# A change to a kernel

A Trainium2 kernel in raw Bass for eight cores. Each change is traced through the code before it is run; then its result is given, and at the end why.

## The inputs

From the reference program:

~~~python
kernel_name = 'mk_macaron_d1_jaxref_2048_0d897a'
~~~

The reference program's inputs, by name, type and shape, before any split over the cores:

~~~text
L0_attn_hidden_states: float32 [4, 4096, 2048]
L0_attn_Wc: float32 [2048, 1024]
L0_attn_bc: float32 [1024]
L0_attn_Wq: float32 [1024, 1024]
L0_attn_bq: float32 [1024]
L0_attn_Wk: float32 [1024, 1024]
L0_attn_bk: float32 [1024]
L0_attn_Wv: float32 [1024, 1024]
L0_attn_bv: float32 [1024]
L0_attn_rel_bias: float32 [257]
L0_attn_Wd: float32 [1024, 2048]
L0_attn_bd: float32 [2048]
L0_ffn_gate_weight: float32 [8, 2048]
L0_ffn_gate_w: float32 [8, 1408, 2048]
L0_ffn_up_w: float32 [8, 1408, 2048]
L0_ffn_down_w: float32 [8, 2048, 1408]
L0_ffn_sh_gate_w: float32 [2816, 2048]
L0_ffn_sh_up_w: float32 [2816, 2048]
L0_ffn_sh_down_w: float32 [2048, 2816]
~~~

## The kernel

This version passes the check below. Parts that the changes do not touch are left out, as marked.

~~~python
import contextlib
import numpy as np
import concourse.bass as bass
import concourse.mybir as mybir
from concourse.bass_core_rust import IndirectOffsetOnAxis
from concourse.bass_utils import run_bass_kernel_spmd
F32 = mybir.dt.float32
BF16 = mybir.dt.bfloat16
I32 = mybir.dt.int32
U8 = mybir.dt.uint8
AF = mybir.ActivationFunctionType
ALU = mybir.AluOpType
AX = mybir.AxisListType.X
NCORES = 8
H = 2048
HC = 1024
KT = H // 128
JC = HC // 128
TOK = 2048
# ... lines 20 to 25 left out
UNIT = 128
NUG = 5
NDR = 3
class Job:
    pass
class Plan:
    def __init__(self, levels, order, loaders):
        self.levels = levels
        self.row0, self.slot0, row, slot = [], [], 0, 0
        for u, c in levels:
            self.row0.append(row)
            self.slot0.append(slot)
            row, slot = row + u * c * UNIT, slot + c
        self.nslot, self.rows = slot, row
# ... lines 40 to 60 stand in the diff
        j.nq = (m + 3) // 4
        j.G0, j.c0, j.d0, j.D0, j.half, j.eg, j.oc, j.xc = (self.G, self.c, self.d, self.D, self.half, self.eg,
                                                             self.oc, self.xc)
        self.G += j.ng * j.nf
        self.D += 4 * m
        if kind == "S":
            self.half, self.xc = self.half + 4, self.xc + 8
        else:
            self.eg, self.oc = self.eg + 4 * m, self.oc + 4 * j.nq
        for k in range(j.nf):
            self.ug_load.append(self.count(loader + "u", self.c + k, NUG) + (j, k))
# ... lines 72 to 90 stand in the diff
def consts():
    c = np.zeros((128, CST_N), np.float32)
    p = np.arange(128)
# ... lines 94 to 103 left out
RT_CONST, RT_LOGITS, RT_SHIFTED, RT_PREFIX, RT_ROWS, RT_SLOTS = 1, 5, 6, 7, 8, 9
N_CAST = 8 * 15
def cast_chunk(g, D, sems, i):
    if i >= 3:
        g.wait_ge(sems[i % 3], 16 * (i // 3))
    e, r = i // 15, i % 15
    nm, k = ("UG", r) if r < 11 else ("DD", r - 11)
    cols = 2048 if nm == "UG" else 1408
# ... lines 112 to 124 stand in the diff
        nc, pfx = self.nc, self.pfx
        with contextlib.ExitStack() as st:
            def sb(name, shape, dt, **kw):
# ... lines 128 to 134 stand in the diff
            self.xt = sb("xt", [128, 2 * H], F32)
            self.big1, self.big2 = self.xt[:, 0:1024], self.xt[:, H:H + 1024]
            self.hs = sb("hs", [128, 4 * H], BF16)
            self.silu_t = sb("silu", [128, 2 * 512], F32)
# ... lines 139 to 145 stand in the diff
            self.MS = self.L
            self.s1 = sb("s1", [128, 128], F32)
            self.s2 = sb("s2", [128, 128], F32)
            self.selb = sb("selb", [128, 128], BF16)
            self.tot = self.P
# ... lines 151 to 161 stand in the diff
                block.gpsimd(self.pool)
                block.sync(self.sp)
                block.tensor(self.pe)
                block.scalar(self.act)
                block.vector(self.dve)
# ... lines 167 to 172 stand in the diff
        return self.wd[:, (c % NDR) * 5632:(c % NDR + 1) * 5632]
    def load_ug(self, q, job, j):
        c = job.c0 + j
        if c >= NUG:
            _, _, pj, k = self.plan.ug_load[c - NUG]
            q.wait_ge(self.s["ug"], pj.G0 + pj.ng * (k + 1))
        sem = self.s[self.plan.ug_load[c][0]]
        if job.kind == "S":
            q.dma_start(self.ugslot(c).rearrange("p (a b) -> p a b", a=2),
                        self.D["UG"][8 + j // 11, j % 11].rearrange("p (a b) -> p a b", a=2)).then_inc(sem, 16)
        else:
            self.load_expert_chunk(q, job, "UG", 11, j, 4096, 2, self.ugslot(c), sem)
    def load_d(self, q, job, i):
        c = job.d0 + i
        if c >= NDR:
            _, _, pj, k = self.plan.d_load[c - NDR]
            if pj.kind == "R":
                q.wait_ge(self.s["dn"], pj.D0 + pj.m * (k + 1))
            elif k % 2 == 0:
                q.wait_ge(self.s["hf"], pj.half + k // 2 + 1)
            else:
                q.wait_ge(self.s["dn"], pj.D0 + 8 * (k // 2 + 1))
        sem = self.s[self.plan.d_load[c][0]]
        if job.kind == "S":
            q.dma_start(self.dslot(c).rearrange("p (a b) -> p a b", a=4),
                        self.D["DD"][8 + i % 2, i // 2].rearrange("p (a b) -> p a b", a=4)).then_inc(sem, 16)
        else:
            self.load_expert_chunk(q, job, "DD", 4, i, 5632, 4, self.dslot(c), sem)
    def load_expert_chunk(self, q, job, nm, per, i, cols, split, slot, sem):
        if job.loader == "p":
# ... lines 203 to 206 left out
            src = w.rearrange("e c p f -> (e c p f)")[bass.ds(off, size)]
            q.dma_start(slot.rearrange("p (a b) -> p a b", a=split),
                        src.rearrange("(p a b) -> p a b", p=128, a=split)).then_inc(sem, 16)
            q.free_register(q.get_value_cache().lookup(off * 4).val)
        else:
# ... lines 212 to 215 left out
            src = w.rearrange("e c p f -> (e c p f)").bitcast(U8)[bass.ds(off, size)]
            q.dma_start(slot.bitcast(U8), src.rearrange("(p f) -> p f", p=128)).then_inc(sem, 16)
        q.free_register(off.val)
    def load_head(self, q, job):
        if job.kind == "R":
# ... lines 221 to 249 stand in the diff
            for x in range(4):
                g.wait_ge(s["os%d" % x], 16 * len(range(x, self.plan.oc, 4)))
        if t >= 2:
            g.wait_ge(s["cmb"], t - 1)
        for x in range(2):
# ... lines 255 to 258 left out
            ).then_inc(s["hl%d" % k], 16)
    def pool(self, g):
        with g.register(self.pfx + "goff") as self.roff, g.register(self.pfx + "ge0") as e0, \
                g.register(self.pfx + "ge1") as e1:
            self.rexp = (e0, e1)
# ... lines 264 to 310 stand in the diff
                    ).then_inc(s["xs%d" % (n % 2)], 16)
    def sp_base(self, q, t):
# ... lines 313 to 322 stand in the diff
        s = self.s
        q.wait_ge(s["cmb"], t + 1)
        q.dma_start(self.DST[t * 128:(t + 1) * 128, :],
                    self.xt[:, (t % 2) * H:(t % 2 + 1) * H]).then_inc(s["co%d" % (t % 2)], 16)
    def sp(self, q):
        with q.register(self.pfx + "soff") as roff, q.register(self.pfx + "se0") as e0, \
                q.register(self.pfx + "se1") as e1:
            self.roff, self.rexp = roff, (e0, e1)
            self.sp_main(q)
# ... lines 332 to 370 stand in the diff
                    self.load_d(q, job, i)
# ... lines 372 to 379 stand in the diff
            self.sp_sum(q, t)
# ... lines 381 to 399 stand in the diff
        s = self.s
        t.wait_ge(s["re"], 2)
        t.matmul(self.DB[3][:, 128:256], self.cbf[:, 0:128], self.selb[:], start=True, stop=True)
        t.matmul(self.DB[3][:, 256:384], self.cbf[:, 128:256], self.selb[:],
                 start=True, stop=True).then_inc(s["pm"], 1)
    def pe_ug(self, t, job, j):
        s = self.s
        c = job.c0 + j
        w = self.ugslot(c)
        sem, n, _, _ = self.plan.ug_load[c]
        t.wait_ge(s[sem], n)
# ... lines 411 to 420 stand in the diff
                t.matmul(self.GB[G % 2][:, 0:N], w[:, 2048 + k * 128:2048 + (k + 1) * 128], h[:, k, :],
                         start=(k == 0), stop=(k == KT - 1))
            for k in range(KT):
                i = t.matmul(self.UB[G % 2][:, 0:N], w[:, k * 128:(k + 1) * 128], h[:, k, :],
                             start=(k == 0), stop=(k == KT - 1))
            i.then_inc(s["ug"], 1)
    def pe_down_free(self, t, D):
        s = self.s
        if D >= 4:
            first_r, first_s1 = self.S0.D0 + 32, self.S1.D0
            if D - 4 < first_r:
                t.wait_ge(s["evs"], D - 3)
            elif D - 4 < first_s1:
                t.wait_ge(s["evr"], D - 4 - first_r + 1)
            else:
                t.wait_ge(s["evs"], D - 4 - first_s1 + 32 + 1)
    def pe_down_s(self, t, job):
        s = self.s
        for hc in range(4):
            for quad in range(2):
                for half in range(2):
                    c = job.d0 + 2 * hc + half
                    w = self.dslot(c)
                    sem, n, _, _ = self.plan.d_load[c]
                    t.wait_ge(s[sem], n)
                    for ct in range(4):
                        D = job.D0 + 8 * hc + 4 * quad + ct
                        if half == 0:
                            self.pe_down_free(t, D)
                            if D == 0:
                                t.wait_ge(s["rt"], RT_PREFIX)
                        for f in range(11):
                            fk = half * 11 + f
                            if hc == 0 and quad == 0 and ct == 0:
                                t.wait_ge(s["act"], job.G0 + 2 * (fk + 1) - 1)
                            if hc == 0 and quad == 1 and ct == 0 and fk == 0:
                                t.wait_ge(s["act"], job.G0 + 44)
                            a0 = fk * 1024 + quad * 512 + ct * 128
                            i = t.matmul(self.DB[ct][:], self.actb[:, a0:a0 + 128], w[:, f * 512:(f + 1) * 512],
# ... lines 460 to 465 stand in the diff
        s = self.s
        for hc in range(4):
            c = job.d0 + hc
            w = self.dslot(c)
            sem, n, _, _ = self.plan.d_load[c]
            t.wait_ge(s[sem], n)
            for ct in range(job.m):
                D = job.D0 + job.m * hc + ct
                self.pe_down_free(t, D)
                if hc == 0 and ct == 4:
                    t.wait_ge(s["act"], job.G0 + 22)
                for f in range(11):
                    if hc == 0 and ct == 0:
                        t.wait_ge(s["act"], job.G0 + job.ng * f + 1)
                    a0 = f * 1024 + ct * 128
# ... lines 481 to 500 stand in the diff
                self.pe_down_r(t, job)
    def act_x(self, a, tt):
        a.dma_start(self.xt[:, (tt % 2) * H:(tt % 2 + 1) * H],
                    self.SRC[tt * 128:(tt + 1) * 128, :]).then_inc(self.s["xin%d" % (tt % 2)], 16)
    def act_rstd(self, a, tt):
        s = self.s
        sb = (tt % 2) * 32
        st = self.stats
        a.wait_ge(s["lns"], tt + 1)
        a.activation(st[:, sb + 27:sb + 28], st[:, sb + 25:sb + 26], AF.Ln, bias=self.ceps[:, 0:1],
                     scale=1.0).then_inc(s["lnv"], 1)
# ... lines 512 to 517 stand in the diff
        a.dma_start(self.D["SHST"][tt * 128:(tt + 1) * 128, :],
                    self.hs[:, (tt % 4) * H:(tt % 4 + 1) * H]).then_inc(s["st%d" % (tt % 4)], 16)
        if tt + 2 < 16:
            self.act_x(a, tt + 2)
    def act_silu(self, a, job, j, g):
        s = self.s
        G = job.G0 + j * job.ng + g
        N = min(512, job.T - 512 * g)
        a.wait_ge(s["ug"], G + 1)
        if G >= 2:
            a.wait_ge(s["act"], G - 1)
        a.activation(self.silu_t[:, (G % 2) * 512:(G % 2) * 512 + N], self.GB[G % 2][:, 0:N],
                     AF.Silu).then_inc(s["silu"], 1)
    def act_down_s(self, a, job):
        s = self.s
        for k in range(8):
            n = job.xc + k
            hc, row = k // 2, job.row + 512 * (k % 2)
            a.wait_ge(s["evs"], 4 * (n + 1))
            a.dma_start(self.DST[row:row + 512, hc * 512:(hc + 1) * 512].rearrange("(c p) h -> p c h", p=128),
                        self.xt[:, (n % 2) * H:(n % 2 + 1) * H].rearrange("p (c h) -> p c h", c=4)
                        ).then_inc(s["ys%d" % (n % 2)], 16)
    def act_down_r(self, a, job):
# ... lines 541 to 547 stand in the diff
                m = min(4, job.m - 4 * quad)
                ob = self.hs[:, (o % 4) * H:(o % 4) * H + m * 512]
                if o >= 4:
                    a.wait_ge(s["os%d" % (o % 4)], 16 * (o // 4))
                for ct in range(m):
                    g = job.m * hc + 4 * quad + ct
                    D = job.D0 + g
                    a.wait_ge(s["dn"], D + 1)
                    a.copy(ob[:, ct * 512:(ct + 1) * 512], self.DB[D % 4][:]).then_inc(s["evr"], 1)
                a.wait_ge(s["evr"], job.eg + g + 1)
                row = job.row + 512 * quad
# ... lines 559 to 561 left out
    def act(self, a):
# ... lines 563 to 565 left out
        a.wait_ge(s["rt"], RT_CONST)
        for tt in range(8):
# ... lines 568 to 581 stand in the diff
            if job.kind == "S":
                self.act_down_s(a, job)
            else:
                self.act_down_r(a, job)
    def chained(self, v, inst):
        self.vc += 1
        inst.then_inc(self.s["vch"], 1)
        v.wait_ge(self.s["vch"], self.vc)
    def dve_stats(self, v, tt):
        s = self.s
# ... lines 592 to 598 stand in the diff
            i = v.bn_stats(st[:, sb + 6 * k:sb + 6 * k + 6],
                           self.xt[:, x * H + k * 512:x * H + (k + 1) * 512])
            self.chained(v, i)
        v.bn_aggr(st[:, sb + 24:sb + 26], st[:, sb:sb + 24]).then_inc(s["lns"], 1)
    def dve_norm(self, v, tt):
        s = self.s
        x = tt % 2
# ... lines 606 to 619 stand in the diff
        N = min(512, job.T - 512 * g)
        v.wait_ge(s["silu"], G + 1)
        v.wait_ge(s["ug"], G + 1)
        if j == 0 and g == 0 and job.n > 0:
            v.wait_ge(s["dn"], job.D0)
        a0 = j * 1024 + g * 512
        v.tensor_tensor(self.actb[:, a0:a0 + N], self.UB[G % 2][:, 0:N],
                        self.silu_t[:, (G % 2) * 512:(G % 2) * 512 + N], ALU.mult).then_inc(s["act"], 1)
    def dve_down_s(self, v, job):
# ... lines 629 to 647 stand in the diff
                self.chained(v, i)
            else:
                i.then_inc(s["cmb"], 1)
    def route_1(self, v):
        s = self.s
        L3 = self.L[:].rearrange("p (t e) -> p t e", e=8)
        v.wait_ge(s["rt"], RT_LOGITS)
        self.chained(v, v.reduce_max(self.sm[:, 0:16], L3, axis=AX))
        v.tensor_tensor(L3, L3, self.sm[:, 0:16].unsqueeze(2).to_broadcast([128, 16, 8]),
                        ALU.subtract).then_inc(s["rt"], 1)
    def route_2(self, v):
        s, sm, P = self.s, self.sm, self.P
        P3 = P[:].rearrange("p (t e) -> p t e", e=8)
        P4 = P[:].rearrange("p (t g x) -> p t g x", g=4, x=2)
        v.wait_ge(s["re"], 1)
# ... lines 663 to 667 left out
        mine = gm.unsqueeze(3).to_broadcast([128, 16, 4, 4])
# ... lines 669 to 671 left out
        lo = self.cst[:, C_LO4:C_LO4 + 16].rearrange("p (g x) -> p g x", g=4).unsqueeze(1) \
# ... lines 673 to 679 left out
        self.chained(v, v.reduce_sum(gr, b1, axis=AX))
# ... lines 681 to 683 left out
    def route_3(self, v):
        M3 = self.MS[:].rearrange("p (t e) -> p t e", e=8)
        mine = M3.unsqueeze(3).to_broadcast([128, 16, 8, 8])
        other = M3.unsqueeze(2).to_broadcast([128, 16, 8, 8])
        lo = self.cst[:, C_LO8:C_LO8 + 64].rearrange("p (g x) -> p g x", g=8).unsqueeze(1) \
# ... lines 689 to 696 left out
        self.chained(v, v.reduce_sum(A3, b1, axis=AX))
# ... lines 698 to 705 left out
        v.tensor_tensor(self.selb[:], self.s1[:], self.s2[:], ALU.add).then_inc(s["re"], 1)
    def route_5(self, v):
        s, sm = self.s, self.sm
# ... lines 709 to 712 left out
        v.tensor_copy(self.R_[:], self.DB[3][:, 128:256]).then_inc(s["rt"], 1)
        src = tot
        for d, dst in ((1, A), (2, B), (4, A), (8, B)):
            self.chained(v, v.tensor_copy(dst[:, 0:8 * d], src[:, 0:8 * d]))
            self.chained(v, v.tensor_tensor(dst[:, 8 * d:128], src[:, 8 * d:128], src[:, 0:128 - 8 * d], ALU.add))
            src = dst
# ... lines 719 to 727 left out
    def route_level(self, v, lv):
        sm = self.sm
        size, count = self.plan.levels[lv]
# ... lines 731 to 764 left out
    def route_slots(self, v, lv):
        s = self.s
        size, count = self.plan.levels[lv]
# ... lines 768 to 784 left out
            v.tensor_copy(self.eidi[:, 0:n], self.eidf[:, 0:n]).then_inc(s["rt"], 1)
    def route_rows_start(self, v):
        sm = self.sm
        T, prev = sm[:, 200:208], sm[:, 208:216]
# ... lines 789 to 793 left out
    def route_rows(self, v, lv):
        sm = self.sm
        T, prev, nb, t1 = (sm[:, 200 + 8 * k:208 + 8 * k] for k in range(4))
# ... lines 797 to 799 left out
        rows = 128.0 * self.plan.levels[lv][0]
        here, after = self.lv_cols(lv), self.lv_cols(lv + 1)
# ... lines 802 to 817 left out
        v.tensor_copy(self.posi[:], self.posf[:]).then_inc(self.s["rt"], 1)
# ... lines 819 to 841 left out
    def dve(self, v):
        s = self.s
        self.vc = 0
        v.memset(self.ceps[:], EPS).then_inc(s["rt"], 1)
        self.dve_stats(v, 0)
# ... lines 847 to 870 stand in the diff
    def __init__(self, nc, pfx, SRC, DST, WAP, EYE, BT, D, cast_sems):
        self.nc, self.pfx = nc, pfx
        self.SRC, self.DST, self.WAP, self.EYE, self.BT = SRC, DST, WAP, EYE, BT
        self.D, self.cast_sems = D, cast_sems
    def run(self, sem_stack):
        nc, pfx = self.nc, self.pfx
        outer = contextlib.ExitStack()
        with outer:
            def sb(st, name, shape, dt, **kw):
                return st.enter_context(nc.sbuf_tensor(pfx + name, shape, dt, **kw))
            self.s = {n: sem_stack.enter_context(nc.semaphore(pfx + n)) for n in self.SEMS}
# ... lines 882 to 902 left out
                self.hT = sb(st, "hT", [128, KT * TOK], BF16, side="right")
                self.stats = sb(st, "stats", [128, 16], F32, side="right")
# ... lines 905 to 944 left out
    def pool1(self, g):
# ... lines 946 to 949 left out
        for nm, buf in (("bc", self.bcs), ("bk", self.bks), ("bv", self.bvs)):
            g.dma_start(buf[:], self.WAP[nm].rearrange("(j p) -> p j", p=128),
                        allow_slow_non_contiguous=True).then_inc(s["const"], 16)
        g.dma_start(self.bqs[:], self.WAP["bq"].rearrange("(j p) -> p j", p=128),
                    allow_slow_non_contiguous=True).then_inc(s["bq"], 16)
# ... lines 955 to 961 left out
        for tt in range(16):
# ... lines 963 to 970 left out
        for tt in range(16):
# ... lines 972 to 996 left out
        st = self.stats
        a.wait_ge(s["cvec"], 1)
        for tt in range(16):
# ... lines 1000 to 1028 left out
        st = self.stats
# ... lines 1030 to 1035 left out
        for tt in range(16):
# ... lines 1037 to 1056 left out
        for n, buf in zip("qkv", self.wqkv):
# ... lines 1058 to 1093 left out
        for tt in range(16):
# ... lines 1095 to 1108 left out
    def pe3(self, t):
        s = self.s
        for w in range(NWIN):
            for jc in range(JC):
                V = w * JC + jc
# ... lines 1114 to 1157 left out
        for tt in range(16):
# ... lines 1159 to 1188 left out
    def dve3(self, v):
        s = self.s
        for it in range(64):
            V, hh, sl = it // 2, it % 2, it % 2
            w, jc, hb = V // JC, V % JC, hh * 64
# ... lines 1194 to 1214 left out
        for tt in range(16):
            xs = tt % 2
            v.wait_ge(s["x%d" % xs], 16 * (8 + tt // 2 + 1))
# ... lines 1218 to 1222 left out
def build_program():
    nc = bass.Bass("TRN2", target_bir_lowering=False)
    X = nc.dram_tensor("x", [TOK, H], F32, kind="ExternalInput").ap()
    Y = nc.dram_tensor("y", [TOK, H], F32, kind="ExternalOutput").ap()
    X1 = nc.dram_tensor("x1", [TOK, H], F32, kind="Internal").ap()
    X2 = nc.dram_tensor("x2", [TOK, H], F32, kind="Internal").ap()
    EYE = nc.dram_tensor("eye", [128, 128], F32, kind="ExternalInput").ap()
    D = {"GW": nc.dram_tensor("gwT", [H, 8], F32, kind="ExternalInput").ap(),
         "CST": nc.dram_tensor("cst", [128, CST_N], F32, kind="ExternalInput").ap(),
         "UG": nc.dram_tensor("ug", [10, 11, 128, 4096], F32, kind="ExternalInput").ap(),
# ... lines 1233 to 1241 stand in the diff
        ("Wd", [HC, H]), ("bc", [HC]), ("bq", [HC]), ("bk", [HC]), ("bv", [HC]),
        ("bd", [H]))}
# ... lines 1244 to 1252 stand in the diff
    parts = [w.reshape(n, 11, 128, KT, 128).transpose(0, 1, 4, 3, 2).reshape(n, 11, 128, 2048) for w in (up, gate)]
    return np.ascontiguousarray(np.concatenate(parts, axis=3))
# ... lines 1255 to 1258 left out
def kernel(**inputs):
# ... lines 1260 to 1264 left out
    up = np.concatenate([get("up_w"), get("sh_up_w").reshape(2, F, H)], axis=0)
    gate = np.concatenate([get("gate_w"), get("sh_gate_w").reshape(2, F, H)], axis=0)
    down = np.concatenate([get("down_w"), get("sh_down_w").reshape(H, 2, F).transpose(1, 0, 2)], axis=0)
    com = {
# ... lines 1269 to 1275 stand in the diff
        "Wq": np.ascontiguousarray(np.asarray(inputs["L0_attn_Wq"], dtype=f32)),
        "Wk": np.ascontiguousarray(np.asarray(inputs["L0_attn_Wk"], dtype=f32)),
        "Wv": np.ascontiguousarray(np.asarray(inputs["L0_attn_Wv"], dtype=f32)),
        "Wd": np.ascontiguousarray(np.asarray(inputs["L0_attn_Wd"], dtype=f32)),
# ... lines 1280 to 1296 left out
~~~

## The check

Each version is built for the chip and then run in the instruction-level simulator with its race detector on. The run must end, and the outputs must be finite and agree with the reference within bounds. A version can fail by a data race, a semaphore race, a deadlock, NaN or inf, wrong values, a read of memory that it has not written, or a refusal by the build. The simulator fills memory that was never written with NaN and refuses most reads of bytes that still belong to an earlier tile.

## Change 1, to the kernel above

~~~diff
--- before.py
+++ after.py
@@ -40,21 +40,21 @@
         self.jobs, self.ug_load, self.d_load = [], [], []
         self.G = self.c = self.d = self.D = self.half = self.eg = self.oc = self.xc = 0
         self.counts = {}
-        self.tcount, self.tuser = [1, 1, 2], [None, None, None]
-        self.add("S", 8, 0, None, loaders[0], (0, 1), first=True)
+        self.tile = -8
+        self.add("S", 8, 0, None, loaders[0])
         done = [0] * len(levels)
         for u in order:
             lv = [x[0] for x in levels].index(u)
             i = done[lv]
             done[lv] += 1
-            prev = self.jobs[-1].bufs
-            bufs = (0, 1) if u > 4 else ((2,) if 2 not in prev else ((0,) if 0 not in prev else (1,)))
-            self.add("R", u, self.row0[lv] + i * u * UNIT, self.slot0[lv] + i, loaders[1], bufs)
-        self.add("S", 8, 1024, None, loaders[0], (0, 1))
+            self.add("R", u, self.row0[lv] + i * u * UNIT, self.slot0[lv] + i, loaders[1])
+        self.add("S", 8, 1024, None, loaders[0])
         assert done == [c for _, c in levels]
-    def add(self, kind, m, row, slot, loader, bufs, first=False):
+    def add(self, kind, m, row, slot, loader):
         j = Job()
-        j.n, j.kind, j.m, j.row, j.slot, j.loader, j.bufs = len(self.jobs), kind, m, row, slot, loader, bufs
+        j.n, j.kind, j.m, j.row, j.slot, j.loader = len(self.jobs), kind, m, row, slot, loader
+        j.tile = self.tile
+        self.tile += m
         j.T = m * UNIT
         j.ng = (j.T + 511) // 512
         j.nf, j.nd = (22, 8) if kind == "S" else (11, 4)
@@ -72,19 +72,12 @@
         for k in range(j.nd):
             self.d_load.append(self.count(loader + "d", self.d + k, NDR) + (j, k))
         self.c, self.d = self.c + j.nf, self.d + j.nd
-        j.tr = []
-        for b in bufs:
-            if not first:
-                self.tcount[b] += 1
-            j.tr.append((b, self.tcount[b], self.tuser[b]))
-        for b in bufs:
-            self.tuser[b] = j
         self.jobs.append(j)
     def count(self, name, c, ring):
         sem = "%s%d" % (name, c % ring)
         self.counts[sem] = self.counts.get(sem, 0) + 1
         return sem, 16 * self.counts[sem]
-PLAN1 = Plan([(8, 4), (4, 4), (2, 2), (1, 1)], [4, 8, 2, 4, 8, 1, 4, 8, 2, 4, 8], "pp")
+PLAN1 = Plan([(8, 4), (4, 4), (2, 2), (1, 1)], [4, 8, 2, 8, 4, 8, 1, 4, 8, 2, 4], "pp")
 PLAN2 = Plan([(4, 7), (2, 5), (1, 4)], [4, 1, 2, 4, 2, 4, 1, 4, 2, 4, 1, 2, 4, 2, 1, 4], "ps")
 SROWS = max(PLAN1.rows, PLAN2.rows)
 C_LO4, C_LO8, C_E, C_K128, C_SL, C_THR, CST_N = 0, 16, 80, 88, 105, 113, 376
@@ -112,13 +105,17 @@
     g.dma_start(D[nm + "B"][e, k].rearrange("p (c b) -> (p c) b", b=cols),
                 D[nm][e, k].rearrange("p (c b) -> (p c) b", b=cols)).then_inc(sems[i % 3], 16)
 class Ffn:
-    SEMS = ("const cpool rt xin0 xin1 lns lnv h st0 st1 st2 st3 tr0 tr1 tr2 pu0 pu1 pu2 pu3 pu4 pd0 pd1 pd2 ug silu "
-            "act hf dn evs evr xs0 xs1 ys0 ys1 os0 os1 os2 os3 lg re pm hl0 hl1 hl2 hl3 "
-            "sc0 sc1 sc2 sc3 cmb co0 co1 vch").split()
+    SEMS = ("const cpool rt lns lnv h pu0 pu1 pu2 pu3 pu4 pd0 pd1 pd2 ug silu act hf dn "
+            "evs evr os0 os1 os2 os3 lg re pm ta tae tb tbe rg0 rg1 rg2 rg3 ids tbl "
+            "cmb vch").split()
+    SHARED = {"st": (4, 16 * 4), "hl": (4, 16 * 8), "xin": (2, 16 * 16), "co": (2, 16 * 8), "xs": (2, 16 * 8),
+              "ys": (2, 16 * 8)}
     SEMS_SP = "su0 su1 su2 su3 su4 sd0 sd1 sd2".split()
-    def __init__(self, nc, pfx, first, plan, SRC, DST, D, cast_sems):
+    def __init__(self, nc, pfx, first, plan, SRC, DST, D, cast_sems, shared):
         self.nc, self.pfx, self.first, self.plan = nc, pfx, first, plan
         self.SRC, self.DST, self.D, self.cast_sems = SRC, DST, D, cast_sems
+        self.shared = shared
+        self.base = {n: 0 if first else per for n, (_, per) in self.SHARED.items()}
         self.jobs = plan.jobs
         self.S0, self.S1, self.R = plan.jobs[0], plan.jobs[-1], plan.jobs[1:-1]
     def run(self, sem_stack):
@@ -128,7 +125,12 @@
                 return st.enter_context(nc.sbuf_tensor(pfx + name, shape, dt, **kw))
             names = self.SEMS + (["z"] if self.first else self.SEMS_SP)
             self.s = {n: sem_stack.enter_context(nc.semaphore(pfx + n)) for n in names}
-            self.hT = sb("hT", [128, 3 * KT * 512], BF16, is_transpose_dest=True)
+            self.s.update(self.shared)
+            self.hT = sb("hT", [128, 3 * KT * 512], BF16)
+            self.rows = self.hT[:, 2 * KT * 512:3 * KT * 512]
+            self.eyeb = sb("eyeb", [128, 128], BF16)
+            self.tid = sb("tid", [128, 16], I32)
+            self.tab = sb("tab", [128, self.plan.rows // 128], I32)
             self.wug = sb("wug", [128, NUG * 4096], BF16)
             self.wd = sb("wd", [128, NDR * 5632], BF16)
             self.actb = sb("actb", [128, 22 * 1024], BF16)
@@ -139,7 +141,6 @@
             self.gwb = sb("gwb", [128, KT * 8], BF16)
             self.cst = sb("cst", [128, CST_N - 256], F32)
             self.cbf = sb("cbf", [128, 256], BF16)
-            self.stats = sb("stats", [128, 2 * 32], F32)
             self.ceps = sb("ceps", [128, 1], F32)
             self.L = sb("L", [128, 128], F32)
             self.P = sb("P", [128, 128], F32)
@@ -151,11 +152,12 @@
             self.A = sb("A", [128, 128], F32)
             self.Bt = sb("B", [128, 128], F32)
             self.sm = sb("sm", [128, 328], F32)
+            self.stats = self.sm[:, 200:264]
             self.w12 = sb("w12", [128, 32], F32)
-            self.posf = sb("posf", [128, 32], F32)
+            self.posf = self.sm[:, 288:320]
             self.posi = sb("posi", [128, 32], I32)
-            self.eidf = sb("eidf", [128, 32], F32)
-            self.eidi = sb("eidi", [128, 32], I32)
+            self.eidf = self.sm[:, 256:288]
+            self.eidi = sb("eidi", [128, 16], I32)
             bank = [st.enter_context(nc.psum_tensor(pfx + "ps%d" % i, [128, 512], F32)) for i in range(8)]
             self.UB, self.GB, self.DB = bank[0:2], bank[2:4], bank[4:8]
             with nc.Block() as block:
@@ -167,6 +169,17 @@
     def ht(self, buf, n):
         b = buf * KT * 512
         return self.hT[:, b:b + KT * n].rearrange("p (k t) -> p k t", k=KT)
+    def row_slot(self, x):
+        return self.rows[:, (x % 4) * H:(x % 4 + 1) * H]
+    def after_down(self, job, i):
+        if job is self.S1:
+            return []
+        nxt, n, i0 = self.jobs[job.n + 1], 4 * job.m, (16 if job is self.S0 else 0)
+        if i < i0:
+            return []
+        total = 4 * nxt.m
+        lo, hi = (i - i0) * total // (n - i0), (i - i0 + 1) * total // (n - i0)
+        return [(nxt, s // 4, s % 4) for s in range(lo, hi)]
     def ugslot(self, c):
         return self.wug[:, (c % NUG) * 4096:(c % NUG + 1) * 4096]
     def dslot(self, c):
@@ -221,29 +234,38 @@
             q.reg_load(self.rexp[job.n % 2], self.eidi[0:1, job.slot:job.slot + 1])
         for j in range(NUG):
             self.load_ug(q, job, j)
-    def pool_scatter(self, g):
+    def pool_table(self, g):
         s = self.s
         g.wait_ge(s["rt"], RT_ROWS)
         if self.first:
-            g.wait_ge(s["z"], 16 * ((SROWS + 511) // 512))
-        for x in range(4):
-            g.wait_ge(s["st%d" % x], 16 * 4)
-        for t in range(2):
-            self.pool_hs_load(g, t)
+            g.wait_ge(s["z"], 16)
         for t in range(16):
-            if t + 2 < 16:
-                self.pool_hs_load(g, t + 2)
-            g.wait_ge(s["hl%d" % (t % 4)], 16 * (t // 4 + 1))
             for x in range(2):
                 g.indirect_dma_start(
-                    self.D["HS"], IndirectOffsetOnAxis(ap=self.posi[:, x * 16 + t: x * 16 + t + 1], axis=0),
-                    self.hs[:, (t % 4) * H:(t % 4 + 1) * H], None).then_inc(s["sc%d" % (t % 4)], 16)
-    def pool_hs_load(self, g, t):
-        s = self.s
-        if t >= 4:
-            g.wait_ge(s["sc%d" % (t % 4)], 32 * (t // 4))
-        g.dma_start(self.hs[:, (t % 4) * H:(t % 4 + 1) * H],
-                    self.D["SHST"][t * 128:(t + 1) * 128, :]).then_inc(s["hl%d" % (t % 4)], 16)
+                    self.D["IDX"], IndirectOffsetOnAxis(ap=self.posi[:, x * 16 + t: x * 16 + t + 1], axis=0),
+                    self.tid[:, t:t + 1], None).then_inc(s["ids"], 16)
+        g.wait_ge(s["ids"], 16 * 32)
+        n = self.plan.rows
+        g.dma_start(self.tab[:], self.D["IDX"][0:n, :].rearrange("(u p) o -> p (u o)", p=128),
+                    allow_slow_non_contiguous=True).then_inc(s["tbl"], 16)
+        g.wait_ge(s["tbl"], 16)
+        g.wait_ge(s["lg"], 4)
+        for x in range(4):
+            g.wait_ge(s["st%d" % x], self.base["st"] + 16 * 4)
+    def pool_rows(self, g, job, lo, hi):
+        s = self.s
+        for i in range(lo, min(hi, job.m)):
+            x = job.tile + i
+            if x >= 4:
+                g.wait_ge(s["tb"], 4 * (x - 3))
+            if job.kind == "R":
+                u = job.row // 128 + i
+                g.indirect_dma_start(
+                    self.row_slot(x), None, self.D["SHST"],
+                    IndirectOffsetOnAxis(ap=self.tab[:, u:u + 1], axis=0)).then_inc(s["rg%d" % (x % 4)], 16)
+            else:
+                r = job.row + i * 128
+                g.dma_start(self.row_slot(x), self.D["SHST"][r:r + 128, :]).then_inc(s["rg%d" % (x % 4)], 16)
     def pool_gather(self, g, t):
         s = self.s
         if t == 0:
@@ -264,47 +286,46 @@
             self.pool_main(g)
     def pool_main(self, g):
         s = self.s
+        g.dma_start(self.eyeb[:], self.D["EYE"]).then_inc(s["cpool"], 16)
         g.dma_start(self.gwb[:].rearrange("p (k e) -> p k e", k=KT),
                     self.D["GW"].rearrange("(k p) e -> p k e", p=128)).then_inc(s["cpool"], 16)
         g.dma_start(self.cbf[:], self.D["CST"][:, 0:256]).then_inc(s["cpool"], 16)
-        mine = [job for job in self.jobs if job.loader == "p"]
-        self.load_head(g, mine[0])
+        g.iota(self.tid[:], [[128, 16]], base=0, channel_multiplier=1)
+        routed_here = self.R[0].loader == "p"
+        self.load_head(g, self.S0)
         for i in range(NDR):
-            self.load_d(g, mine[0], i)
-        for n, job in enumerate(mine):
-            nxt = mine[n + 1] if n + 1 < len(mine) else None
+            self.load_d(g, self.S0, i)
+        for job in self.jobs:
+            nxt = self.jobs[job.n + 1] if job is not self.S1 else None
+            mine = job.loader == "p"
             for j in range(NUG, job.nf):
-                self.load_ug(g, job, j)
+                if mine:
+                    self.load_ug(g, job, j)
                 if job is self.S1 and j >= 6:
                     self.pool_gather(g, j - 6)
+                if nxt is not None and job is not self.S0 and j == NUG:
+                    self.pool_rows(g, nxt, 0, 4)
             if job is self.S0:
-                self.pool_scatter(g)
+                self.pool_table(g)
+                self.pool_rows(g, nxt, 0, 4)
                 g.wait_ge(s["rt"], RT_SLOTS)
-            if nxt is not None and nxt is not self.S1:
+            if nxt is not None and nxt.loader == "p" and nxt is not self.S1:
                 self.load_head(g, nxt)
-            for i in range(NDR, job.nd):
-                self.load_d(g, job, i)
+            if mine:
+                for i in range(NDR, job.nd):
+                    self.load_d(g, job, i)
+            if nxt is not None:
+                self.pool_rows(g, nxt, 4, 8)
             if nxt is self.S1:
                 self.load_head(g, nxt)
-            if nxt is not None:
+            if nxt is not None and nxt.loader == "p":
                 for i in range(NDR):
                     self.load_d(g, nxt, i)
-    def sp_transpose_rows(self, q, src, row, n, buf):
-        q.dma_start(self.ht(buf, n), src[row:row + n, :], transpose=True).then_inc(self.s["tr%d" % buf], 16)
-    def sp_transpose(self, q, job):
-        s = self.s
-        src = self.D["HS"] if job.kind == "R" else self.D["SHST"]
-        for g, (buf, _, user) in enumerate(job.tr):
-            if user is None:
-                q.wait_ge(s["lg"], 4)
-            else:
-                q.wait_ge(s["ug"], user.G0 + user.ng * user.nf)
-            self.sp_transpose_rows(q, src, job.row + 512 * g, min(512, job.T - 512 * g), buf)
     def sp_xs(self, q, job, k, src):
         s = self.s
         n = job.xc + k
         if n >= 2:
-            q.wait_ge(s["ys%d" % (n % 2)], 16 * (n // 2))
+            q.wait_ge(s["ys%d" % (n % 2)], self.base["ys"] + 16 * (n // 2))
         hc, row = k // 2, job.row + 512 * (k % 2)
         q.dma_start(self.xt[:, (n % 2) * H:(n % 2 + 1) * H].rearrange("p (c h) -> p c h", c=4),
                     src[row:row + 512, hc * 512:(hc + 1) * 512].rearrange("(c p) h -> p c h", p=128)
@@ -313,10 +334,10 @@
         s = self.s
         x = t % 2
         if t < 2:
-            q.wait_ge(s["ys%d" % x], 16 * 4)
-            q.wait_ge(s["ys%d" % (1 - x)], 16 * 4)
+            q.wait_ge(s["ys%d" % x], self.base["ys"] + 16 * 4)
+            q.wait_ge(s["ys%d" % (1 - x)], self.base["ys"] + 16 * 4)
         else:
-            q.wait_ge(s["co%d" % x], 16 * (t // 2))
+            q.wait_ge(s["co%d" % x], self.base["co"] + 16 * (t // 2))
         src = self.DST if t < 8 else self.SRC
         q.dma_start(self.xt[:, x * H:(x + 1) * H], src[t * 128:(t + 1) * 128, :]).then_inc(s["xin%d" % x], 16)
     def sp_sum(self, q, t):
@@ -332,39 +353,23 @@
     def sp_main(self, q):
         s = self.s
         q.dma_start(self.cst[:], self.D["CST"][:, 256:CST_N]).then_inc(s["const"], 16)
-        for g in range(4):
-            for x in range(4):
-                q.wait_ge(s["st%d" % x], 16 * (g + 1))
-            if g == 3:
-                q.wait_ge(s["lg"], 3)
-            self.sp_transpose_rows(q, self.D["SHST"], 512 * g, 512, min(g, 2))
         if self.first:
-            for r in range(0, SROWS, 512):
-                n = min(512, SROWS - r)
-                q.dma_start(self.D["HS"][r:r + n, :].rearrange("(c p) h -> c p h", p=128),
-                            self.D["Z"].unsqueeze(0).to_broadcast([n // 128, 128, H])).then_inc(s["z"], 16)
+            n = SROWS // 128
+            q.dma_start(self.D["IDX"].rearrange("(u p) o -> u (p o)", p=128),
+                        self.D["Z"][0:n, 0:128].bitcast(I32)).then_inc(s["z"], 16)
         q.wait_ge(s["rt"], RT_SLOTS)
         for k in range(8):
             self.sp_xs(q, self.S0, k, self.SRC)
-        for x in range(4):
-            q.wait_ge(s["sc%d" % x], 16 * 8)
-        self.sp_transpose(q, self.R[0])
         if self.R[0].loader == "s":
             for x in range(3):
                 q.wait_ge(self.cast_sems[x], 16 * N_CAST // 3)
             self.load_head(q, self.R[0])
             for i in range(NDR):
                 self.load_d(q, self.R[0], i)
-        for job in self.R:
-            nxt = self.jobs[job.n + 1]
-            if job.loader == "s":
-                late = job in [user for _, _, user in nxt.tr]
+            for job in self.R:
+                nxt = self.jobs[job.n + 1]
                 for j in range(NUG, job.nf):
                     self.load_ug(q, job, j)
-                    if j == 6 and not late:
-                        self.sp_transpose(q, nxt)
-                if late:
-                    self.sp_transpose(q, nxt)
                 if nxt is not self.S1:
                     self.load_head(q, nxt)
                 for i in range(NDR, job.nd):
@@ -372,8 +377,6 @@
                 if nxt is not self.S1:
                     for i in range(NDR):
                         self.load_d(q, nxt, i)
-            else:
-                self.sp_transpose(q, nxt)
         self.sp_base(q, 0)
         self.sp_base(q, 1)
         for t in range(16):
@@ -381,19 +384,48 @@
             if t + 2 < 16:
                 self.sp_base(q, t + 2)
         for x in range(2):
-            q.wait_ge(s["co%d" % x], 16 * 8)
+            q.wait_ge(s["co%d" % x], self.base["co"] + 16 * 8)
         for k in range(8):
             self.sp_xs(q, self.S1, k, self.DST)
         for x in range(2):
-            q.wait_ge(s["ys%d" % x], 16 * 8)
-    def pe_logits(self, t, q, buf, count):
-        s = self.s
-        t.wait_ge(s["tr%d" % buf], 16 * count)
+            q.wait_ge(s["ys%d" % x], self.base["ys"] + 16 * 8)
+    def pe_norm_tile(self, t, tt):
+        s = self.s
+        t.wait_ge(s["h"], tt + 1)
+        h = self.hs[:, (tt % 4) * H:(tt % 4 + 1) * H]
+        for k4 in range(4):
+            n = 4 * tt + k4
+            if n >= 2:
+                t.wait_ge(s["tae"], n - 1)
+            for k in range(4):
+                i = t.matmul(self.DB[n % 2][:, k * 128:(k + 1) * 128], h[:, (4 * k4 + k) * 128:(4 * k4 + k + 1) * 128],
+                             self.eyeb[:], start=True, stop=True)
+            i.then_inc(s["ta"], 1)
+    def pe_row_tile(self, t, job, i, k4):
+        s = self.s
+        x = job.tile + i
+        n = 4 * x + k4
+        if k4 == 0:
+            t.wait_ge(s["rg%d" % (x % 4)], 16 * (x // 4 + 1))
+            if i == 0:
+                t.wait_ge(s["act"], job.G0)
+        if n >= 4:
+            t.wait_ge(s["tbe"], n - 3)
+        b = (self.GB + self.UB)[n % 4]
+        for k in range(4):
+            o = (4 * k4 + k) * 128
+            m = t.matmul(b[:, k * 128:(k + 1) * 128], self.row_slot(x)[:, o:o + 128], self.eyeb[:],
+                         start=True, stop=True)
+        m.then_inc(s["tb"], 1)
+    def pe_logits(self, t, q, buf):
+        s = self.s
+        t.wait_ge(s["tae"], 16 * (q + 1))
+        if q > 0:
+            t.wait_ge(s["rt"], RT_CONST + q)
         h = self.ht(buf, 512)
         for c in range(4):
-            o = 8 * c
             for k in range(KT):
-                i = t.matmul(self.DB[q][:, o:o + 8], h[:, k, c * 128:(c + 1) * 128],
+                i = t.matmul(self.DB[2][:, 8 * c:8 * c + 8], h[:, k, c * 128:(c + 1) * 128],
                              self.gwb[:, k * 8:(k + 1) * 8], start=(k == 0), stop=(k == KT - 1))
         i.then_inc(s["lg"], 1)
     def pe_prefix(self, t):
@@ -411,10 +443,9 @@
         for g in range(job.ng):
             G = job.G0 + j * job.ng + g
             N = min(512, job.T - 512 * g)
-            buf, count, _ = job.tr[g]
-            h = self.ht(buf, N)
-            if j == 0:
-                t.wait_ge(s["tr%d" % buf], 16 * count)
+            h = self.ht(g, N)
+            if j == 0 and job is not self.S0:
+                t.wait_ge(s["tbe"], 4 * (job.tile + job.m))
             if G >= 2:
                 t.wait_ge(s["act"], G - 1)
             for k in range(KT):
@@ -460,6 +491,8 @@
                                          start=(fk == 0), stop=(fk == 21))
                         if half == 1:
                             i.then_inc(s["dn"], 1)
+                            for step in self.after_down(job, D - job.D0):
+                                self.pe_row_tile(t, *step)
                         elif quad == 1 and ct == 3:
                             i.then_inc(s["hf"], 1)
     def pe_down_r(self, t, job):
@@ -481,20 +514,24 @@
                     i = t.matmul(self.DB[D % 4][:], self.actb[:, a0:a0 + 128], w[:, f * 512:(f + 1) * 512],
                                  start=(f == 0), stop=(f == 10))
                 i.then_inc(s["dn"], 1)
+                for step in self.after_down(job, D - job.D0):
+                    self.pe_row_tile(t, *step)
     def pe(self, t):
         s = self.s
-        t.wait_ge(s["cpool"], 32)
-        self.pe_logits(t, 0, 0, 1)
-        self.pe_logits(t, 1, 1, 1)
+        t.wait_ge(s["cpool"], 48)
+        for tt in range(8):
+            self.pe_norm_tile(t, tt)
+            if tt % 4 == 3:
+                self.pe_logits(t, tt // 4, tt // 4)
         for job in self.jobs:
             for j in range(job.nf):
-                if job is self.S0 and j == 8:
-                    self.pe_logits(t, 2, 2, 1)
-                if job is self.S0 and j == 12:
-                    self.pe_logits(t, 3, 2, 2)
+                if job is self.S0 and j in (6, 11):
+                    self.pe_logits(t, 2 if j == 6 else 3, 2)
                 if job is self.S0 and j == 16:
                     self.pe_prefix(t)
                 self.pe_ug(t, job, j)
+                if job is self.S0 and (j < 4 or 6 <= j < 10):
+                    self.pe_norm_tile(t, 8 + j if j < 4 else 6 + j)
             if job.kind == "S":
                 self.pe_down_s(t, job)
             else:
@@ -512,6 +549,16 @@
         a.wait_ge(s["lnv"], 2 * tt + 1)
         a.activation(st[:, sb + 26:sb + 27], st[:, sb + 27:sb + 28], AF.Exp, bias=0.0,
                      scale=-0.5).then_inc(s["lnv"], 1)
+    def act_evict_tile(self, a, tt):
+        s = self.s
+        h = self.ht(min(tt // 4, 2), 512)
+        for k4 in range(4):
+            n = 4 * tt + k4
+            a.wait_ge(s["ta"], n + 1)
+            if tt == 12 and k4 == 0:
+                a.wait_ge(s["lg"], 3)
+            a.copy(h[:, 4 * k4:4 * k4 + 4, (tt % 4) * 128:(tt % 4 + 1) * 128],
+                   self.DB[n % 2][:].rearrange("p (k t) -> p k t", k=4)).then_inc(s["tae"], 1)
     def act_stage(self, a, tt):
         s = self.s
         a.wait_ge(s["h"], tt + 1)
@@ -541,7 +588,7 @@
         s = self.s
         if job is self.R[0]:
             for x in range(4):
-                a.wait_ge(s["sc%d" % x], 16 * 8)
+                a.wait_ge(s["st%d" % x], self.base["st"] + 16 * 4)
         for hc in range(4):
             for quad in range(job.nq):
                 o = job.oc + hc * job.nq + quad
@@ -568,14 +615,18 @@
             self.act_rstd(a, tt)
             if tt > 0:
                 self.act_stage(a, tt - 1)
+                self.act_evict_tile(a, tt - 1)
         self.act_stage(a, 7)
+        self.act_evict_tile(a, 7)
         for job in self.jobs:
             for j in range(job.nf):
                 for g in range(job.ng):
                     self.act_silu(a, job, j, g)
-                if job is self.S0 and j < 8:
-                    self.act_rstd(a, 8 + j)
-                    self.act_stage(a, 8 + j)
+                if job is self.S0 and (j < 4 or 6 <= j < 10):
+                    tt = 8 + j if j < 4 else 6 + j
+                    self.act_rstd(a, tt)
+                    self.act_stage(a, tt)
+                    self.act_evict_tile(a, tt)
                 if job is self.S0 and j == 12:
                     a.wait_ge(s["rt"], RT_SHIFTED)
                     a.activation(self.P[:], self.L[:], AF.Exp).then_inc(s["re"], 1)
@@ -592,7 +643,7 @@
         x = tt % 2
         sb = x * 32
         st = self.stats
-        v.wait_ge(s["xin%d" % x], 16 * (tt // 2 + 1))
+        v.wait_ge(s["xin%d" % x], self.base["xin"] + 16 * (tt // 2 + 1))
         if tt >= 2:
             v.wait_ge(s["h"], tt - 1)
         for k in range(4):
@@ -606,14 +657,15 @@
         sb = x * 32
         v.wait_ge(s["lnv"], 2 * tt + 2)
         if tt >= 4:
-            v.wait_ge(s["st%d" % (tt % 4)], 16 * (tt // 4))
+            v.wait_ge(s["st%d" % (tt % 4)], self.base["st"] + 16 * (tt // 4))
+            v.wait_ge(s["ta"], 4 * (tt - 3))
         v.tensor_scalar(self.hs[:, (tt % 4) * H:(tt % 4 + 1) * H], self.xt[:, x * H:(x + 1) * H],
                         self.stats[:, sb + 24:sb + 25], self.stats[:, sb + 26:sb + 27],
                         ALU.subtract, ALU.mult).then_inc(s["h"], 1)
     def dve_logits(self, v, q):
         s = self.s
         v.wait_ge(s["lg"], q + 1)
-        v.tensor_copy(self.L[:, 32 * q:32 * q + 32], self.DB[q][:, 0:32]).then_inc(s["rt"], 1)
+        v.tensor_copy(self.L[:, 32 * q:32 * q + 32], self.DB[2][:, 0:32]).then_inc(s["rt"], 1)
     def dve_mul(self, v, job, j, g):
         s = self.s
         G = job.G0 + j * job.ng + g
@@ -629,19 +681,33 @@
         s = self.s
         for k in range(8):
             n = job.xc + k
-            v.wait_ge(s["xs%d" % (n % 2)], 16 * (n // 2 + 1))
+            v.wait_ge(s["xs%d" % (n % 2)], self.base["xs"] + 16 * (n // 2 + 1))
             for ct in range(4):
                 v.wait_ge(s["dn"], job.D0 + 4 * k + ct + 1)
                 r = self.xt[:, (n % 2) * H + ct * 512:(n % 2) * H + (ct + 1) * 512]
                 v.scalar_tensor_tensor(r, self.DB[ct][:], 0.5, r, ALU.mult, ALU.add).then_inc(s["evs"], 1)
+                for step in self.after_down(job, 4 * k + ct):
+                    self.dve_evict_rows(v, *step)
+    def dve_evict_rows(self, v, job, i, k4):
+        s = self.s
+        g = i // 4
+        n = 4 * (job.tile + i) + k4
+        h = self.ht(g, min(512, job.T - 512 * g))
+        v.wait_ge(s["tb"], n + 1)
+        v.tensor_copy(h[:, 4 * k4:4 * k4 + 4, (i % 4) * 128:(i % 4 + 1) * 128],
+                      (self.GB + self.UB)[n % 4][:].rearrange("p (k t) -> p k t", k=4)).then_inc(s["tbe"], 1)
+    def dve_down_r(self, v, job):
+        for i in range(4 * job.m):
+            for step in self.after_down(job, i):
+                self.dve_evict_rows(v, *step)
     def dve_combine(self, v, t):
         s = self.s
         x = t % 2
         y = self.xt[:, x * H:(x + 1) * H]
-        v.wait_ge(s["xin%d" % x], 16 * (8 + t // 2 + 1))
+        v.wait_ge(s["xin%d" % x], self.base["xin"] + 16 * (8 + t // 2 + 1))
         for k in range(2):
             hb = 2 * x + k
-            v.wait_ge(s["hl%d" % hb], 16 * (4 + t // 2 + 1))
+            v.wait_ge(s["hl%d" % hb], self.base["hl"] + 16 * (t // 2 + 1))
             i = v.scalar_tensor_tensor(y, self.hs[:, hb * H:(hb + 1) * H], self.w12[:, 16 * k + t:16 * k + t + 1],
                                        y, ALU.mult, ALU.add)
             if k == 0:
@@ -847,24 +913,27 @@
         for tt in range(1, 8):
             self.dve_stats(v, tt)
             self.dve_norm(v, tt - 1)
+            if tt == 6:
+                self.dve_logits(v, 0)
         self.dve_norm(v, 7)
-        self.dve_logits(v, 0)
         self.dve_logits(v, 1)
         for job in self.jobs:
             for j in range(job.nf):
-                if job is self.S0 and j in (8, 12):
-                    self.dve_logits(v, 2 if j == 8 else 3)
+                if job is self.S0 and j in (6, 11):
+                    self.dve_logits(v, 2 if j == 6 else 3)
                 for g in range(job.ng):
                     self.dve_mul(v, job, j, g)
                     if job is self.S0:
                         self.dve_route(v, j, g)
-                if job is self.S0 and j < 8:
-                    self.dve_stats(v, 8 + j)
-                    self.dve_norm(v, 8 + j)
+                if job is self.S0 and (j < 4 or 6 <= j < 10):
+                    self.dve_stats(v, 8 + j if j < 4 else 6 + j)
+                    self.dve_norm(v, 8 + j if j < 4 else 6 + j)
                 if job is self.S1 and 4 <= j < 20:
                     self.dve_combine(v, j - 4)
             if job.kind == "S":
                 self.dve_down_s(v, job)
+            else:
+                self.dve_down_r(v, job)
 class Attn:
     SEMS = ("const cvec bq wc wq wk wv wd x0 x1 lnq lns lnv vch h lt lc mm ev qmm qev vt vpc sm mx ex dg "
             "pt ptc cm cx om oe o0 o1").split()
@@ -1233,9 +1302,10 @@
          "DD": nc.dram_tensor("dd", [10, 4, 128, 5632], F32, kind="ExternalInput").ap(),
          "UGB": nc.dram_tensor("ug_c", [10, 11, 128, 4096], BF16, kind="Internal").ap(),
          "DDB": nc.dram_tensor("dd_c", [10, 4, 128, 5632], BF16, kind="Internal").ap(),
-         "Z": nc.dram_tensor("zeros", [128, H // 2], F32, kind="ExternalInput").ap().bitcast(BF16),
+         "EYE": EYE,
+         "Z": nc.dram_tensor("zeros", [128, 128], F32, kind="ExternalInput").ap(),
          "SHST": nc.dram_tensor("shstage", [TOK, H], BF16, kind="Internal").ap(),
-         "HS": nc.dram_tensor("hslots", [SROWS, H], BF16, kind="Internal").ap(),
+         "IDX": nc.dram_tensor("rowtoken", [SROWS, 1], I32, kind="Internal").ap(),
          "O": nc.dram_tensor("oslots", [SROWS, H], BF16, kind="Internal").ap()}
     WAP = {k: nc.dram_tensor(k, shp, F32, kind="ExternalInput").ap() for k, shp in (
         ("Wc", [H, HC]), ("Wq", [HC, HC]), ("Wk", [HC, HC]), ("Wv", [HC, HC]),
@@ -1244,9 +1314,11 @@
     BT = nc.dram_tensor("bt", [4, 128, WIN], F32, kind="ExternalInput").ap()
     with contextlib.ExitStack() as st:
         cast_sems = [st.enter_context(nc.semaphore("cast%d" % i)) for i in range(3)]
-        Ffn(nc, "f1", True, PLAN1, X, X1, D, cast_sems).run(st)
+        shared = {"%s%d" % (n, i): st.enter_context(nc.semaphore("f%s%d" % (n, i)))
+                  for n, (k, _) in Ffn.SHARED.items() for i in range(k)}
+        Ffn(nc, "f1", True, PLAN1, X, X1, D, cast_sems, shared).run(st)
         Attn(nc, "at", X1, X2, WAP, EYE, BT, D, cast_sems).run(st)
-        Ffn(nc, "f2", False, PLAN2, X2, Y, D, cast_sems).run(st)
+        Ffn(nc, "f2", False, PLAN2, X2, Y, D, cast_sems, shared).run(st)
     return nc
 def pack_ug(up, gate):
     n = up.shape[0]
@@ -1269,7 +1341,7 @@
         "eye": np.eye(128, dtype=f32),
         "gwT": np.ascontiguousarray(get("gate_weight").T),
         "cst": consts(),
-        "zeros": np.zeros((128, H // 2), f32),
+        "zeros": np.zeros((128, 128), f32),
         "ug": pack_ug(up, gate),
         "dd": pack_down(down),
         "Wc": np.ascontiguousarray(np.asarray(inputs["L0_attn_Wc"], dtype=f32)),
~~~

### Trace

1. The hunks in order.
- Plan: `tr`, `bufs` and `tcount` go; `j.tile` starts at -8. PLAN1's order changes.
- Sems: xin/st/hl/co/xs/ys become shared with `self.base`. ta/tae/tb/tbe/rg/ids/tbl are new; tr/sc/pm-era counts are replaced.
- SBUF: `rows` aliases hT buffer 2; `stats`, `posf`, `eidf` alias `sm`; `eyeb`, `tid`, `tab` are new; `eidi` shrinks to 16 columns.
- Pool: the row scatter becomes `pool_table` plus `pool_rows`; an `iota` is added.
- SP: transposes are dropped and IDX is zeroed.
- PE: transposes by matmul with `eyeb` into DB[0..1] or GB/UB. Logits go to DB[2].
- ACT and DVE: evictions, and moved logits and norm steps.
- Program: IDX, EYE, a smaller Z, and shared sems.

2. Plan counts. The new order has four 8s, four 4s, two 2s and one 1, so `assert done == ...` holds. PLAN1 rows are 53*128 = 6784 and PLAN2 rows are 42*128. PLAN2 has 7+5+4 = 16 slots, which `eidi` [128,16] just holds.

3. Shared bases. xin gets 8 loads per parity for the norm and 8 for the combine, 16*16. st gets 4 per slot. `hl` gets 8 per buffer, co 8, xs and ys 8 (n = 0..15). Every figure equals its `SHARED` entry, and each is consumed to its total before the block ends (`q.wait_ge(s["ys%d" % x], self.base["ys"] + 16 * 8)` and its kin). The second instance starts from exact values.

4. Norm tiles. `pe_norm_tile` for n=2 waits tae>=1, so DB[0] is evicted before reuse; n=63 waits tae>=62. `dve_norm(4)` waits ta>=4 and st0>=base+16, so both readers of hs slot 0 are done. Is `lg` 1 reachable where DVE waits, after norm 5? ACT evicts tile 3 after rstd 4, and DVE has issued stats 4 by then, so it is. Logits q=1,2,3 wait rt>=2,3,4, which `dve_logits` 0,1,2 supply after RT_CONST=1. DB[2] is therefore read before each rewrite. The first S0 `pe_ug` has no new wait, but `pe_logits(1)` waited tae>=32, all eight tiles.

5. Buffer 2. Tiles 8..11 fill it, logits 2 reads it at j=6, and ACT's tile 12 waits lg>=3. Row loads into the same bytes follow `g.wait_ge(s["lg"], 4)`. The aliasing is ordered.

6. S0's down projection starts on DB[0..3]. DB[0..1] were drained by the tae>=64 wait in logits 3, and DB[2..3] by rt>=RT_PREFIX. No bank is shared.

7. Row tiles. R[0].tile is 0. `pool_rows` at x=4 waits tb>=4, tile 0's four steps; at x=12 it waits 36, tile 8. PE waits rg at 16*(x//4+1), then `act` >= next G0 before touching GB/UB, so the silu and mul readers are finished. n=4 waits tbe>=1. The next job's `pe_ug` waits tbe>=4*(tile+m). hT buffers 0 and 1 are rewritten only after tb, behind all `pe_ug` of the current job on the in-order PE.

8. Could these waits circle? For m=4 followed by m=8, `after_down` gives 2 steps per index, so chunk 0 needs tiles 0 and 1. Pool loaded tiles 0..3 at j==NUG. Pool's chunk 3 load waits for chunk 0, then tiles 4..7 wait for tb from tiles 0..3. For m=1 followed by m=8, 8 steps fall on each index, again tiles 0 and 1 in the first quarter. For S0 (i0=16, 16 steps) tiles 0..3 are loaded before chunks 3..7, and chunk 7 needs hf of chunk 4. DVE's order is evs i, then the evictions of index i, which PE's order matches. No cycle appears.

9. Layout of the transposes: lhsT is tokens x 128 columns and the moving operand is the identity, so the output is columns x tokens in fp32 PSUM. The eviction writes `h[:, 4*k4:4*k4+4, tile columns]`, matching `pe_ug`. `ht(0,128)` for m=1 is [128,16,128]. The EYE load casts fp32 to bf16 on the gpsimd queue, where a cast is allowed. PE waits cpool>=48, three loads.

10. Index table. The zero fill covers 53 rows of 128 values from Z, and Pool waits z>=16. Scatters are drained at ids 512 and the table at tbl 16. In the second instance stale entries are valid token numbers, so padding rows gather finite data. All of SHST is stored before the gather, by the st waits.

11. Who writes `tid`? `g.iota(self.tid[:], [[128, 16]], base=0, channel_multiplier=1)`, with no `.then_inc`. The reader is `self.tid[:, t:t + 1], None).then_inc(s["ids"], 16)`, a DMA issued later from the same gpsimd queue. Does any wait between them carry the iota's completion? The Pool waits between are `ug`-type load waits, rt>=8 and z>=16. They come from PE, DVE and SP's DMA. PE's progress depends on cpool, which is raised by DMAs issued before the iota. None is raised by the iota, nor by anything that waits for it.

12. Might queue order suffice? The Trainium skill's GPSIMD page says completion gates only what waits on the instruction's semaphore, and that a core starts the next instruction once its own share is done while others may still be writing. Descriptors are generated by a pair of cores and the SDMA engines read all 128 partitions of `tid`. Thus no order is stated from iota write to DMA read. The kernel itself acts on this rule elsewhere: ACT's `a.copy(...).then_inc(s["evr"], 1)` is followed by `a.wait_ge(s["evr"], job.eg + g + 1)` before its own output DMA, and DVE passes through `chained`. The elapsed time is long, so the values would be right, but no edge exists.

13. Aliases in `sm`. `stats` (200..263) has its last use at norm 15, j=9, before logits 3. `posf` 288..319 and `eidf` 256..287 could meet columns used in route_level and route_slots, whose lines are left out; no guess is made. SBUF changes by +532 -576 bytes per partition, which shrinks.

14. SP now reaches `sp_base` earlier in the first instance. It still waits both ys>=64, so xt is free and DST rows are stored. The scratch halves of xt are released by RT_SLOTS before `sp_xs`.

15. Weighing. Semaphore counts, banks and the row ring all close. What remains open is the iota write of `tid` read by the scatter DMAs without a semaphore, present on every schedule in both instances. The forecast is a data race on `tid`; the remaining doubt is whether the detector takes Pool's own queue order as enough.

Verdict before the run: it fails with a data race (chance of passing: 42 in 100).

### Result

The version failed with a data race.

~~~text
RaceCondition: Single-core race (core 0)
READ(f1tid) without proper synchronization with prior op WRITE(f1tid) which is Pool instruction #8, but this READ is only synchronized with Pool instructions through #4. The current op is SDMA packets on SWDGE queue 0 (qPoolDynamic) engines 0,1,2,3,4,5,6,7,8,9,10,11,12,13,14,15 (#28 on engine 0).
Prior Instruction I-49 :  PL Iota out=[dt.int32@f1tid_set:[[16, 128], [1, 16]]] pattern=[[128, 16]] base=0 channel_multiplier=1 
Current Instruction I-95 :  PL DMACopy out=[dt.int32@rowtoken_set:[[1, 6784], [1, 1]]] in=[dt.int32@f1tid_set:[[16, 128], [1, 1]], dt.int32@f1posi_set:[[32, 128], [1, 1]], R[Pool_last_index]] queue=qPoolDynamic mode=Copy oob_is_err=True cce_op=AluOpType.bypass single_packet=False ant_dge_precooked=False  update:S[f1ids]+=16
~~~

## Trying a fix

Steps 11 and 12 found this. The unsynchronised write of `f1tid` (I-49, Pool #8) is the `iota`; I-95 is a scatter reading it, covered only through Pool #4. The repair tried here is the iota's own increment and a wait before the scatter loop.

~~~diff
--- before.py
+++ after.py
@@ -107,5 +107,5 @@
 class Ffn:
     SEMS = ("const cpool rt lns lnv h pu0 pu1 pu2 pu3 pu4 pd0 pd1 pd2 ug silu act hf dn "
-            "evs evr os0 os1 os2 os3 lg re pm ta tae tb tbe rg0 rg1 rg2 rg3 ids tbl "
+            "evs evr os0 os1 os2 os3 lg re pm ta tae tb tbe rg0 rg1 rg2 rg3 tok ids tbl "
             "cmb vch").split()
     SHARED = {"st": (4, 16 * 4), "hl": (4, 16 * 8), "xin": (2, 16 * 16), "co": (2, 16 * 8), "xs": (2, 16 * 8),
@@ -240,4 +240,5 @@
         if self.first:
             g.wait_ge(s["z"], 16)
+        g.wait_ge(s["tok"], 1)
         for t in range(16):
             for x in range(2):
@@ -291,5 +292,5 @@
                     self.D["GW"].rearrange("(k p) e -> p k e", p=128)).then_inc(s["cpool"], 16)
         g.dma_start(self.cbf[:], self.D["CST"][:, 0:256]).then_inc(s["cpool"], 16)
-        g.iota(self.tid[:], [[128, 16]], base=0, channel_multiplier=1)
+        g.iota(self.tid[:], [[128, 16]], base=0, channel_multiplier=1).then_inc(s["tok"], 1)
         routed_here = self.R[0].loader == "p"
         self.load_head(g, self.S0)
~~~

The iota raises `tok` to 1 on completion, and Pool waits for it before issuing any scatter, in both instances. Each instance has its own `tok` and increments it once, so the count holds, and the wait depends on nothing later, so it cannot deadlock. The cost is one semaphore per instance. The remaining risk is a fault hidden behind this first report: the column aliases in `sm`, whose users are partly left out, or the row ring. Chance of passing: 77 in 100.

The patched version passed the check.

The run confirms that the patched version passes the check; it was not run on a chip. It cures the fault: the scatters are issued only after the `iota` has completed. It adds no wider order and gives up no part of the change, only one semaphore per instance. No other Pool compute instruction is printed, so no second place to mend shows. The `sm` aliases raised no report, but no run tested them alone.

## Why change 1 failed

The deciding rule is the race detector's; the nearest one in the Trainium skill's GPSIMD Engine Reference is that completion gates what waits on the instruction's semaphore and does not hold back the next Pool instruction. The run shows that the checker asks for that wait before a DMA from the same queue too. Before the change no `tid` existed: the scatters took rows from `hs`, behind a wait on `hl`, and indices from `posi`, behind `rt`.

For a chip the pages state no order for the pair either. The iota is small, though, and the routing work behind `RT_ROWS` lies between, so stale token numbers look unlikely in practice.

The trace in hindsight. The forecast was right, by the real cause. Steps 11 and 12 decided it: no increment on the iota, and no transitive wait.

Step 8 is false in "For m=1 followed by m=8": neither plan has that pair. In PLAN1 the 1 is followed by 4, giving 16 steps over 4 indexes, so 4 per index, one tile each. Its finding of no cycle is unaffected. Step 1 is false in "tr/sc/pm-era counts are replaced" as to `pm`, which stays in `SEMS`.

Step 11 gives `cpool` alone for PE's progress. PE also waits for weight loads that Pool issues after the iota, but nothing makes those loads wait for the iota's completion, so the conclusion holds.

Step 12's "the values would be right" was a guess. Step 13 left the `posf` and `eidf` aliases open on left-out lines. The patched version passes with them unchanged, which settles them for the check only. The result also settles the doubt of step 15: Pool queue order does not satisfy the detector.

To carry over. When a change adds a Pool compute instruction whose output a later DMA reads, look for something that orders the two before the DMA is issued, such as an increment on that instruction and a wait that carries it, directly or through another engine's semaphore, or an explicit drain, even when both sit on the Pool queue with many unrelated waits between them.
